# A change to a kernel

A Trainium2 kernel in raw Bass. Each change is traced through the code before it is run; then its result is given, and at the end why.

## The inputs

From the reference program:

~~~python
kernel_name = 'mk_macaron_d1_jaxref_r4_6a38c8'
~~~

The reference program's inputs, by name, type and shape:

~~~text
L0_attn_resid: float32 [2, 1024, 1024]
L0_attn_Wq: float32 [1024, 1024]
L0_attn_Wk: float32 [1024, 256]
L0_attn_Wv: float32 [1024, 256]
L0_attn_Wo: float32 [1024, 1024]
L0_ffn_gate_w: float32 [8, 1024]
L0_ffn_base_w: float32 [1024, 1024]
L0_ffn_base_b: float32 [1024]
L0_ffn_lora_A: float32 [8, 16, 1024]
L0_ffn_lora_B: float32 [8, 1024, 16]
~~~

## The kernel

This version passes the check below. Parts that the changes do not touch are left out, as marked.

~~~python
from contextlib import ExitStack
import numpy as np
import concourse.bass as bass
from concourse import mybir
F32 = mybir.dt.float32
F32R = mybir.dt.float32r
BF16 = mybir.dt.bfloat16
U32 = mybir.dt.uint32
ALU = mybir.AluOpType
ACT = mybir.ActivationFunctionType
P = 128
B, T, D = 2, 1024, 1024
N = B * T
KC = D // P
NT = N // P
HALF = 512
NH, NKV, DH = 32, 8, 32
G = NH // NKV
NG = B * NKV
# ... lines 20 to 28 left out
def wait_apart(eng, sem, value, passed):
    eng.wait_ge(sem, value)
    eng.sem_inc(passed, 1)
# ... lines 32 to 39 left out
def ffn_stage(nc, name, x_src, x_dst, fw, base_b, consts, prep=None, attn=None):
    RAW = 4
    PIECE = KC * D // NT
    with ExitStack() as ctx:
        def sb(n, shape, dt):
            return ctx.enter_context(nc.sbuf_tensor(f"{name}_{n}", shape, dt))
        def sem(n):
            return ctx.enter_context(nc.semaphore(f"{name}_{n}"))
# ... lines 48 to 83 left out
        ps = ctx.enter_context(nc.psum_tensor(f"{name}_ps", [P, 8, HALF], F32))
# ... lines 85 to 90 left out
        items = ([("gate", 0), ("A", 0), ("B", 0)] + [("base", o) for o in range(KC)]) if prep else []
        EARLY = 2
        def raw_count(i):
            return 16 * sum(1 for j in range(i + 1) if j % RAW == i % RAW and items[j][0] != "B")
# ... lines 95 to 108 left out
        passed = sem("passed")
# ... lines 110 to 123 left out
        exp_done = sem("exp_done")
# ... lines 125 to 163 left out
        def _(sp):
# ... lines 165 to 174 left out
            for i, (kind, k) in enumerate(items):
# ... lines 176 to 191 left out
            sp.dma_start(half_bias[:], base_b.rearrange("(a n) -> a n", a=1).broadcast_to([P, D])).then_inc(bias_loaded, 16)
# ... lines 193 to 195 left out
            if prep:
                sp.wait_ge(w_lo_done, len(items))
# ... lines 198 to 200 left out
            def step(i, t, u, more):
# ... lines 202 to 208 left out
                if prep:
                    piece = bass.ds((4 * i + u) * PIECE, PIECE)
                    sp.wait_ge(wq_lo_done, 4 * i + (u + 1))
                    sp.dma_start(wq_raw[:, u % 2, :], prep["Wq"][bass.ds((2 * i + u // 2) * P, P), (u % 2) * PIECE:(u % 2 + 1) * PIECE]).then_inc(wq_loaded[u % 2], 16)
                    for part in range(2):
                        sp.dma_start(prep["copy"]["wt"][part][:, piece], flat(fw["wt"][part])[:, piece].bitcast(F32)).then_inc(copy_stored, 16)
# ... lines 215 to 237 left out
        def _(pe):
# ... lines 239 to 246 left out
            def turn_raw(i):
                kind, s = items[i][0], i % RAW
# ... lines 249 to 274 left out
            def base(t, par, half):
                pe.wait_ge(ffn_added, 2 * t + half + 1)
                cols = slice(half * HALF, (half + 1) * HALF)
                for c in range(KC):
                    split_products(pe, ffn_ps[:, half, :], hT_hi[:, par, c, :], hT_lo[:, par, c, :],
                                   wt_hi[:, c, cols], wt_lo[:, c, cols], c == 0, False)
# ... lines 281 to 283 left out
            def lora(t):
                pe.wait_ge(lowT_lo_done, t + 1)
                for half in range(2):
                    cols = slice(half * HALF, (half + 1) * HALF)
                    split_products(pe, ffn_ps[:, half, :], lowT_hi[:], lowT_lo[:], bt_hi[:, cols], bt_lo[:, cols],
                                   False, True).then_inc(ffn_done, 1)
            def project(t, u):
                par = u % 2
                pe.wait_ge(ctx_loaded[par], 32 * (t // 2) + 32)
                for half in range(2):
                    pe.wait_ge(wo_added, 2 * t + half + 1)
                    cols = slice(half * HALF, (half + 1) * HALF)
                    for c in range(KC):
                        last = split_products(pe, wo_ps[:, half, :], ctxT[:, par, 0, c, :], ctxT[:, par, 1, c, :],
                                              wo_hi[:, c, cols], wo_lo[:, c, cols], c == 0, c == KC - 1)
                    last.then_inc(wo_done, 1)
            if attn:
                pe.wait_ge(ctx_loaded[0], 32)
                pe.wait_ge(ctx_loaded[1], 32)
                for c in range(KC):
                    pe.wait_ge(w_lo_done, c + 1)
                    for t, banks in enumerate((wo_ps, ffn_ps)):
                        for half in range(2):
                            cols = slice(half * HALF, (half + 1) * HALF)
                            last = split_products(pe, banks[:, half, :], ctxT[:, t, 0, c, :], ctxT[:, t, 1, c, :],
                                                  wo_hi[:, c, cols], wo_lo[:, c, cols], c == 0, c == KC - 1)
# ... lines 310 to 318 left out
            for i in range(EARLY, len(items)):
                turn_raw(i)
            if prep:
                pe.wait_ge(w_lo_done, len(items))
# ... lines 323 to 337 left out
        def _(act):
            def high_weight(i):
                kind, k = items[i]
                act.wait_ge(raw_turned, i + 1)
                act.activation(weight_view(kind, k, 0), turned_view(i, kind), ACT.Copy,
                               scale=0.5 if kind == "base" else 1.0).then_inc(w_hi_done, 1)
            def high_hT(t, par):
                act.wait_ge(h_turned, t + 1)
                act.activation(hT_hi[:, par, :, :], hT_ps, ACT.Copy).then_inc(hT_hi_done, 1)
# ... lines 347 to 350 left out
            if attn:
                for k in range(KC):
                    act.wait_ge(wo_loaded[k % len(wo_raw)], 16 * (k // len(wo_raw) + 1))
                    act.activation(wo_hi[:, k, :], wo_raw[k % len(wo_raw)], ACT.Copy).then_inc(w_hi_done, 1)
# ... lines 355 to 359 left out
            for i in range(EARLY, len(items)):
                high_weight(i)
            deviation(1)
            def step(i, t, u, more):
                act.wait_ge(route, ROUTE * t + 3)
                act.activation(expgap[:], gap[:], ACT.Exp).then_inc(exp_done, 1)
# ... lines 366 to 369 left out
                act.activation(lowT_hi[:], lowT_ps, ACT.Copy).then_inc(lowT_hi_done, 1)
                if more >= 2:
                    deviation(t + 2)
                if prep:
                    act.wait_ge(wq_loaded[u % 2], (2 * i + u // 2) * 16 + 16)
                    act.activation(wq_piece(0, i, u), wq_raw[:, u % 2, :], ACT.Copy).then_inc(wq_hi_done, 1)
            run_tiles(act, step)
        @block.vector
        def _(dve):
            def low_weight(i):
                kind, k = items[i]
# ... lines 381 to 390 left out
            def layer_norm(i, t, u):
                x = x_ring[:, u % 4, :]
                if attn is None:
# ... lines 394 to 396 left out
                for half in range(2):
                    dve.bn_stats(stats[:, half, :], x[:, half * HALF:(half + 1) * HALF]).then_inc(ln_step, 1)
                wait_apart(dve, ln_step, 4 * t + 2, passed)
                dve.bn_aggr(mv[:], stats[:, :, :].rearrange("p a b -> p (a b)")).then_inc(ln_step, 1)
                dve.wait_ge(std_ready, t + 1)
                dve.reciprocal(rstd[:], std[:]).then_inc(ln_step, 1)
# ... lines 403 to 409 left out
            def routing(t):
                logits = gl_ps[:, ER:ER + E]
                wait_apart(dve, gl_done, t + 1, passed)
                dve.max(top[:], logits).then_inc(route, 1)
                wait_apart(dve, route, ROUTE * t + 1, passed)
# ... lines 415 to 418 left out
                dve.wait_ge(exp_done, t + 1)
                dve.tensor_scalar(onep[:], expgap[:], 1.0, None, ALU.add).then_inc(route, 1)
                dve.wait_ge(route, ROUTE * t + 5)
                dve.reciprocal(w1[:], onep[:]).then_inc(route, 1)
# ... lines 423 to 431 left out
                dve.tensor_tensor(low_s[:].rearrange("p (e r) -> p e r", r=R),
                                  gl_ps[:, 0:ER].rearrange("p (e r) -> p e r", r=R),
                                  w_full[:].broadcast_to([P, E, R]), ALU.mult).then_inc(low_ready, 1)
            def add_projection(i, t, u, banks=wo_ps):
                x_wait(dve, i, u)
                for half in range(2):
                    cols = slice(half * HALF, (half + 1) * HALF)
                    dve.wait_ge(wo_done, 2 * t + half + 1)
                    dve.tensor_tensor(x_ring[:, u % 4, cols], banks[:, half, :], x_ring[:, u % 4, cols],
# ... lines 441 to 456 left out
            for i in range(EARLY, len(items)):
                low_weight(i)
            layer_norm(0, 1, 1)
            def step(i, t, u, more):
# ... lines 461 to 470 left out
                for half in range(2):
                    cols = slice(half * HALF, (half + 1) * HALF)
                    dve.wait_ge(ffn_done, 2 * t + (half + 2))
                    dve.tensor_tensor(x_ring[:, u, cols], ffn_ps[:, half, :], x_ring[:, u, cols],
                                      ALU.add).then_inc(ffn_added, 1)
            run_tiles(dve, step)
def qkv_stage(nc, x_src, wq, w, consts, scr):
    NCH = T // HALF
    TC = HALF // P
    KV = NKV * DH
    WRAW = 4
    NO = KC + KV // P
    with ExitStack() as ctx:
        def sb(n, shape, dt):
            return ctx.enter_context(nc.sbuf_tensor(f"qkv_{n}", shape, dt))
        def sem(n):
            return ctx.enter_context(nc.semaphore(f"qkv_{n}"))
# ... lines 488 to 491 left out
        hT_hi = sb("hT_hi", [P, NCH, KC, HALF], F32R)
        hT_lo = sb("hT_lo", [P, NCH, KC, HALF], F32R)
# ... lines 494 to 502 left out
        rot = sb("rot", [P, 2, HALF], F32)
        rope = sb("rope", [P, 2, HALF], F32)
        rope_hi = sb("rope_hi", [P, 2, HALF], F32R)
        rope_lo = sb("rope_lo", [P, 2, HALF], F32R)
        v_out = sb("v_out", [P, 2, KV], F32)
        ident = sb("ident", [P, P], F32)
        ps = ctx.enter_context(nc.psum_tensor("qkv_ps", [P, 8, HALF], F32))
# ... lines 510 to 512 left out
        passed = sem("passed")
# ... lines 514 to 544 left out
        def _(sp):
# ... lines 546 to 553 left out
            for j in range(KC):
                if j >= WRAW:
                    sp.wait_ge(wkv_lo_done, j - WRAW + 1)
                for cols, src in ((slice(0, KV), w["Wk"]), (slice(KV, 2 * KV), w["Wv"])):
                    sp.dma_start(wkv_raw[:, j % WRAW, cols], src[j * P:(j + 1) * P, :]).then_inc(wkv_loaded[j % WRAW], 16)
# ... lines 559 to 562 left out
        def _(pe):
# ... lines 564 to 582 left out
            def step(b, ch, more):
                pe.wait_ge(hT_lo_done, b * (NCH * TC) + ((ch + 1) * TC + 1))
                for o in range(NO):
# ... lines 586 to 590 left out
                    cols = slice((o % KC) * P, (o % KC + 1) * P)
                    for c in range(KC):
                        last = split_products(pe, ps[:, 2 + g % 4, :], wh[:, c, cols], wl[:, c, cols],
# ... lines 594 to 597 left out
                for s in range(TC):
                    t = ch * TC + s
                    pe.wait_ge(v_copied, b * (NCH * TC) + (t + 1))
                    for c in range(KC):
                        tok = slice(s * P, (s + 1) * P)
# ... lines 603 to 607 left out
        def _(act):
# ... lines 609 to 611 left out
            def high_hT(b, t):
                tile = b * (NCH * TC) + t
                act.wait_ge(h_turned, tile + 2)
                act.activation(hT_hi[:, (t // TC) % NCH, :, (t % TC) * P:(t % TC + 1) * P], hT_ps, ACT.Copy).then_inc(hT_hi_done, 1)
            def high_out(b, g):
                act.wait_ge(rope_done, b * (NCH * NO) + (g + 3))
                act.wait_ge(out_stored[g % 2], b * (NCH * NO * 16) + (g // 2) * 32 + 16)
                act.activation(rope_hi[:, g % 2, :], rope[:, g % 2, :], ACT.Copy).then_inc(hi_done, 1)
            def store_out(b, g):
                ch, o = g // NO, g % NO
                cols = slice(ch * HALF, (ch + 1) * HALF)
                act.wait_ge(hi_done, b * (NCH * NO) + (g + 1))
                act.wait_ge(lo_done, b * (NCH * NO) + (g + 3))
                for part, buf in enumerate((rope_hi, rope_lo)):
                    q_group = scr[("q_hi", "q_lo")[part]][bass.ds(b * NKV + o % KC, 1), ch, :, :]
                    rows = q_group.rearrange("n r t -> (n r) t") if o < KC \
                        else k_rows[part][bass.ds(b * KV + (o - KC) * P, P), cols]
                    act.dma_start(rows, buf[:, g % 2, :].bitcast(F32)).then_inc(out_stored[g % 2], 16)
            def store_v(b, t):
                act.wait_ge(v_copied, b * (NCH * TC) + (t + 3))
                dst = scr["v"][bass.ds(b * NKV, NKV), t * P:(t + 1) * P, :].rearrange("n t d -> t n d")
                act.dma_start(dst, v_out[:, t % 2, :].rearrange("p (n d) -> p n d", d=DH)).then_inc(v_stored[t % 2], 16)
# ... lines 634 to 637 left out
            for j in range(KC):
                act.wait_ge(wkv_loaded[j % WRAW], 32 * (j // WRAW + 1))
                act.activation(wkv_hi[:, j, :], wkv_raw[:, j % WRAW, :], ACT.Copy).then_inc(wkv_hi_done, 1)
            def step(b, ch, more):
# ... lines 642 to 655 left out
                for s in range(TC):
                    t = ch * TC + s
                    act.wait_ge(v_done, b * (NCH * TC) + (t + 2))
                    act.wait_ge(v_stored[t % 2], b * (NCH * TC * 8) + (t // 2) * 16 + 16)
                    act.activation(v_out[:, t % 2, :], ps[:, 6 + t % 2, 0:KV], ACT.Copy).then_inc(v_copied, 1)
                    store_v(b, t)
            run_chunks(act, step)
            for s in range(2):
                act.wait_ge(out_stored[s], B * NCH * NO * 16 + 16)
                act.wait_ge(v_stored[s], B * NCH * TC * 8 + 16)
        @block.gpsimd
        def _(pool):
            pool.memset(eps[:], EPS).then_inc(eps_set, 1)
            for j in range(KC):
                pool.wait_ge(wkv_hi_done, j + 1)
                pool.tensor_tensor(wkv_lo[:, j, :], wkv_raw[:, j % WRAW, :], wkv_hi[:, j, :].bitcast(F32),
                                   ALU.subtract).then_inc(wkv_lo_done, 1)
            pool.wait_ge(const_loaded, CONSTS)
            def low_part(b, g):
                pool.wait_ge(hi_done, b * (NCH * NO) + (g + 1))
                pool.tensor_tensor(rope_lo[:, g % 2, :], rope[:, g % 2, :], rope_hi[:, g % 2, :].bitcast(F32),
                                   ALU.subtract).then_inc(lo_done, 1)
            with pool.Fori(0, B, 1) as b:
                for g in range(NCH * NO):
                    cols = slice((g // NO) * HALF, (g // NO + 1) * HALF)
                    pool.wait_ge(swapped, b * (NCH * NO) + (g + 1))
                    pool.tensor_tensor(rot[:, g % 2, :], rot[:, g % 2, :], sin[:, cols], ALU.mult).then_inc(sin_done, 1)
                    if g % NO >= 1:
                        low_part(b, g - 1)
                    if g % NO == NO - 1:
                        low_part(b, g)
        @block.vector
        def _(dve):
            def layer_norm(b, t):
                tile = b * (NCH * TC) + t
                x = x_ring[:, t % 2, :]
                dve.wait_ge(x_loaded[t % 2], b * (NCH * TC * 8) + 16 * (t // 2 + 1))
                for half in range(2):
                    dve.bn_stats(stats[:, half, :], x[:, half * HALF:(half + 1) * HALF]).then_inc(ln_step, 1)
                wait_apart(dve, ln_step, 4 * tile + 2, passed)
                dve.bn_aggr(mv[:], stats[:, :, :].rearrange("p a b -> p (a b)")).then_inc(ln_step, 1)
                dve.wait_ge(std_ready, tile + 1)
                dve.reciprocal(rstd[:], std[:]).then_inc(ln_step, 1)
                dve.wait_ge(ln_step, 4 * tile + 4)
                dve.wait_ge(h_turned, tile + 1)
                dve.tensor_scalar(h[:], x, mv[:, 0:1], rstd[:, 0:1], ALU.subtract, ALU.mult).then_inc(h_ready, 1)
            def low_hT(b, t):
                at = (slice(None), (t // TC) % NCH, slice(None), slice((t % TC) * P, (t % TC + 1) * P))
                dve.wait_ge(hT_hi_done, b * (NCH * TC) + (t + 1))
                dve.tensor_tensor(hT_lo[at], hT_ps, hT_hi[at].bitcast(F32), ALU.subtract).then_inc(hT_lo_done, 1)
            def rope_sum(b, g):
                dve.wait_ge(sin_done, b * (NCH * NO) + (g + 1))
                dve.wait_ge(cos_done, b * (NCH * NO) + (g + 5))
                dve.tensor_tensor(rope[:, g % 2, :], rope[:, g % 2, :], rot[:, g % 2, :], ALU.add).then_inc(rope_done, 1)
            swap = [(i + DH // 2) % DH for i in range(DH)]
            for t in range(TC):
                layer_norm(0, t)
                low_hT(0, t)
            dve.wait_ge(const_loaded, CONSTS)
            def step(b, ch, more):
                cols = slice(ch * HALF, (ch + 1) * HALF)
                for o in range(NO):
                    g = ch * NO + o
                    bank = ps[:, 2 + g % 4, :]
                    if more and o % 2 == 0 and o // 2 < TC:
                        layer_norm(b, (ch + 1) * TC + o // 2)
                    dve.wait_ge(proj_done, b * (NCH * NO) + (g + 1))
                    wait_apart(dve, rope_done, b * (NCH * NO) + (g + 1), passed)
                    dve.stream_shuffle(rot[:, g % 2, :], bank, swap).then_inc(swapped, 1)
                    dve.wait_ge(lo_done, b * (NCH * NO) + (g + 1))
                    dve.tensor_tensor(rope[:, g % 2, :], bank, cos[:, cols], ALU.mult).then_inc(cos_done, 1)
                    if o >= 1:
                        rope_sum(b, g - 1)
                    if more and o % 2 == 1 and o // 2 < TC:
                        low_hT(b, (ch + 1) * TC + o // 2)
                rope_sum(b, ch * NO + NO - 1)
            run_chunks(dve, step)
def attention_stage(nc, consts, scr, fw, copy):
    NQ = T // P
    QH = NQ // 2
    RING = 3
    SLOTS = 3
# ... lines 738 to 744 stand in the diff
    ROW_LOADS = 2 * 16
    SCALE = float(DH) ** -0.5
    with ExitStack() as ctx:
        def sb(n, shape, dt):
            return ctx.enter_context(nc.sbuf_tensor(f"at_{n}", shape, dt))
        def sem(n):
            return ctx.enter_context(nc.semaphore(f"at_{n}"))
        qs = sb("qs", [KROWS + 2, RING, 2, G, HALF], F32R)
        ks = sb("ks", [KROWS + 2, RING, T], F32R)
        vs = sb("vs", [P, RING, NQ, DH], F32)
        ones = sb("ones", [P, DH], F32)
        probs = sb("probs", [P, PROBS, G, HALF], F32)
        row_max = sb("row_max", [P, 2, G, QH], F32)
        part_max = sb("part_max", [P, G, QH], F32)
        neg_hi = sb("neg_hi", [G * QH, 2, P], F32R)
# ... lines 760 to 766 stand in the diff
        ctx_lo = sb("ctx_lo", [P, 2, HALF], F32R)
        ps = ctx.enter_context(nc.psum_tensor("at_ps", [P, 8, HALF], F32))
        slot_ps = [ps[:, b, :] for b in range(SLOTS)]
        score_ps = [ps[:, SLOTS + b, :] for b in range(BANKS)]
        ctx_ps = ps[:, 6, :]
        sum_ps = ps[:, 7, :]
        stacks_loaded = [sem(f"stacks_loaded{r}") for r in range(RING)]
        passed = sem("passed")
        const_loaded = sem("const_loaded")
        const_ready = sem("const_ready")
        fw_loaded = sem("fw_loaded")
        slot_filled = sem("slot_filled")
        slot_read = sem("slot_read")
        neg_hi_done = sem("neg_hi_done")
        rows_loaded = [sem(f"rows_loaded{h}") for h in range(2)]
        scores_done = sem("scores_done")
# ... lines 783 to 789 stand in the diff
        chi_done = sem("chi_done")
        clo_done = sem("clo_done")
        ctx_stored = [sem(f"ctx_stored{h}") for h in range(2)]
        units = [(half, j) for half in range(2) for j in range(QH * (half + 1))]
        NU = len(units)
        LAST = {QH - 1: 0, NU - 1: 1}
        def queries(u):
            half, j = units[u]
            return max(half * HALF, j * P), (half + 1) * HALF
        diagonal = [u for u in range(NU) if queries(u)[0] == units[u][1] * P]
        rows = [("row", i, g, c) for i in range(NQ) for c in range(i // QH + 1) for g in range(G)]
        at_a = QH * G + G
        first = rows[:at_a] + [("turn", 0)] + rows[at_a:]
        TURN_B = ("turn", 1)
        def row_keys(i, c):
            return min(HALF, (i + 1) * P - c * HALF)
        weight = [row_keys(it[1], it[3]) + 60 if it[0] == "row" else 150 for it in first]
        room = [queries(u)[1] - queries(u)[0] + 150 for u in range(NU)]
        places = [[] for _ in range(NU)]
        done, at = 0.0, 0
        for it, wgt in zip(first, weight):
            while at < NU - 1 and sum(room[:at + 1]) / sum(room) < (done + wgt / 2) / sum(weight):
                at += 1
            places[at].append(it)
            done += wgt
        assert len(places[0]) >= SLOTS
        places[0].insert(SLOTS - 1, TURN_B)
        SEQ = len(first) + 1
        PRE = len(first)
        def place_items(u, more):
            if not more:
                return [(0, TURN_B)] if u == 0 else []
            start = sum(len(pl) for pl in places[:u])
            return [(start + x, it) for x, it in enumerate(places[u])]
        def position(item, more):
            return next(p for u in range(NU) for p, it in place_items(u, more) if it == item)
        def ahead(n, nm, u, more):
            if u + AHEAD < NU:
                return n, nm, u + AHEAD
            return (n + 1, (nm + 1) % RING, u + AHEAD - NU) if more else None
        q_src = [scr[k].rearrange("n h (g d) t -> n d (h g) t", d=DH) for k in ("q_hi", "q_lo")]
        def first_step_over(n):
            return not isinstance(n, int) or n > 0
        block = ctx.enter_context(nc.Block())
        def steps(eng, step):
            step(0, 0, 0, 2)
            loops = (NG - 2) // RING
            with eng.Fori(0, loops, 1) as i:
                for r in range(RING):
                    step(RING * i + (r + 1), (r + 1) % RING, i + (r + 2) // RING, 2 if NG - 1 - RING * loops >= 2 else 1)
            for n in range(RING * loops + 1, NG):
                step(n, n % RING, (n + 1) // RING, min(NG - 1 - n, 2))
        @block.sync
        def _(sp):
            for dst, k in ((ident, "identity"), (score_mask, "score_mask")):
                sp.dma_start(dst[:], consts[k]).then_inc(const_loaded, 16)
            def load(n, nm):
                one = bass.ds(n, 1)
                for row, part in enumerate((0, 0, 1)):
                    sp.dma_start(qs[row * DH:(row + 1) * DH, nm, :, :, :].rearrange("p h g t -> p (h g) t").bitcast(F32),
                                 q_src[part][one, :, :, :].rearrange("n d g t -> (n d) g t")).then_inc(stacks_loaded[nm], 16)
                for row, part in enumerate(("k_hi", "k_lo", "k_hi")):
                    sp.dma_start(ks[row * DH:(row + 1) * DH, nm, :].bitcast(F32),
                                 scr[part][one, :, :].rearrange("n d t -> (n d) t")).then_inc(stacks_loaded[nm], 16)
                sp.dma_start(vs[:, nm, :, :],
                             scr["v"][one, :, :].rearrange("n (j p) d -> p (n j) d", p=P)).then_inc(stacks_loaded[nm], 16)
            def load_rows(nm, half, q):
                sp.wait_ge(slot_read, q + (SLOTS + 1))
                for row, src in enumerate((neg_hi, neg_lo)):
                    dst = qs[KROWS + row:KROWS + row + 1, nm, half, :, :].rearrange("p g t -> p (g t)")
                    sp.dma_start(dst.bitcast(F32), src[:, half, :].bitcast(F32)).then_inc(rows_loaded[half], 16)
            def store(n, half):
                sp.wait_ge(clo_done, 2 * n + (half + 3))
                b, kv = n // NKV, n % NKV
                for buf, name in ((ctx_hi, "ctx_hi"), (ctx_lo, "ctx_lo")):
                    dst = scr[name][bass.ds(b * NQ + half * QH, QH), bass.ds(kv, 1), :, :].rearrange("t k p n -> p (t k) n")
                    sp.dma_start(dst, buf[:, half, :].bitcast(F32).rearrange("p (t n) -> p t n", n=P)).then_inc(ctx_stored[half], 16)
            load(0, 0)
            load(1, 1)
            load_rows(0, 0, at_a)
            for key in ("ag", "bt"):
                for part in range(2):
                    sp.dma_start(flat(fw[key][part]).bitcast(F32), copy[key][part]).then_inc(fw_loaded, 16)
            def step(n, nm, _, more):
                load_rows(nm, 1, SEQ * n + (PRE + position(TURN_B, more)))
                if more >= 2:
                    sp.wait_ge(unit_done, NU * n + PROBS)
                    load(n + 2, (nm + 2) % RING)
                for part in range(2):
                    sp.dma_start(flat(fw["wt"][part])[:, bass.ds(n * PIECE, PIECE)].bitcast(F32),
                                 copy["wt"][part][:, bass.ds(n * PIECE, PIECE)]).then_inc(fw_loaded, 16)
                if more:
                    load_rows((nm + 1) % RING, 0, SEQ * n + (PRE + position(("turn", 0), more)))
                if first_step_over(n):
                    store(n - 1, 1)
                store(n, 0)
            steps(sp, step)
            store(NG - 1, 1)
            for half in range(2):
                sp.wait_ge(ctx_stored[half], 32 * NG + 16)
            sp.wait_ge(fw_loaded, 16 * (4 + 2 * NG))
        @block.gpsimd
        def _(pool):
            pool.memset(ones[:], 1.0).then_inc(const_ready, 1)
            pool.sem_inc(clo_done, 2)
            def mask(n, u):
                tile = probs[:, u % PROBS, :, 0:P]
                wait_apart(pool, exp_done, NU * G * n + (G * (u + 1) + BANKS), passed)
# ... lines 898 to 904 stand in the diff
                pool.wait_ge(chi_done, 2 * n + (half + 1))
                pool.tensor_tensor(ctx_lo[:, half, :], ctxn[:, half, :], ctx_hi[:, half, :].bitcast(F32),
                                   ALU.subtract).then_inc(clo_done, 1)
            for u in range(AHEAD):
                mask(0, u)
            def step(n, nm, _, more):
                for u in range(NU):
                    a = ahead(n, nm, u, more)
                    if a and a[2] in diagonal:
                        mask(a[0], a[2])
                    if first_step_over(n) and u == 4:
                        divide(n - 1, 1)
                    if first_step_over(n) and u == 6:
                        low(n - 1, 1)
                    if u == 9:
                        divide(n, 0)
                    if u == 11:
                        low(n, 0)
            steps(pool, step)
            divide(NG - 1, 1)
# ... lines 925 to 931 stand in the diff
            pe.wait_ge(const_ready, 2)
            pe.wait_ge(const_loaded, 32)
            def slot_item(it, nm, q, slot, all_read=False):
                pe.wait_ge(slot_read, q + (SLOTS if all_read else 1))
                out = slot_ps[slot]
                if it[0] == "turn":
                    pe.transpose(out[0:G * QH, 0:P], row_max[:, it[1], :, :].rearrange("p g q -> p (g q)"),
                                 ident[:]).then_inc(slot_filled, 1)
                    return
                _, i, g, c = it
                keys = row_keys(i, c)
                pe.matmul(out[:, 0:keys], qs[0:KROWS, nm, i // QH, g, (i % QH) * P:(i % QH + 1) * P],
                          ks[0:KROWS, nm, c * HALF:c * HALF + keys], start=True, stop=True).then_inc(slot_filled, 1)
            def scores(n, nm, u, g):
                half, j = units[u]
                a, z = queries(u)
                if j == 0 and g == 0:
                    pe.wait_ge(rows_loaded[half], ROW_LOADS * n + (ROW_LOADS + 16))
                pe.wait_ge(exp_done, NU * G * n + (u * G + g + 1))
                pe.matmul(score_ps[(u * G + g) % BANKS][:, 0:z - a], ks[:, nm, j * P:(j + 1) * P], qs[:, nm, half, g, a - half * HALF:z - half * HALF],
                          start=True, stop=True).then_inc(scores_done, 1)
            def products(n, nm, u):
                half, j = units[u]
                a, z = queries(u)
                at = slice(a - half * HALF, z - half * HALF)
                if u in diagonal:
# ... lines 958 to 964 stand in the diff
                        last = pe.matmul(bank[g * DH:(g + 1) * DH, at], stat, probs[:, u % PROBS, g, 0:z - a],
                                         start=j == 0, stop=u in LAST)
                last.then_inc(unit_done, 1)
            pe.wait_ge(stacks_loaded[0], LOADS)
            for q, it in enumerate(first):
                slot_item(it, 0, q, q % SLOTS)
            for u in range(AHEAD):
                for g in range(G):
                    scores(0, 0, u, g)
            def step(n, nm, turns, more):
                for u in range(NU):
                    items = place_items(u, more)
                    a = ahead(n, nm, u, more)
                    cut = [0, len(items) // 4, len(items) // 2, 3 * len(items) // 4, len(items)]
                    for g in range(G):
                        if a:
                            scores(*a, g)
                        for p, it in items[cut[g]:cut[g + 1]]:
                            if it == first[0]:
                                pe.wait_ge(stacks_loaded[(nm + 1) % RING], turns * LOADS + LOADS)
                            slot_item(it, (nm + 1) % RING, SEQ * n + (PRE + p), (PRE + SEQ * nm + p) % SLOTS, not more)
                    products(n, nm, u)
            steps(pe, step)
        @block.scalar
        def _(act):
            def negative(n, half, q, slot):
                act.wait_ge(slot_filled, q + 1)
                act.wait_ge(rows_loaded[half], ROW_LOADS * n + 16)
                act.activation(neg_hi[:, half, :], slot_ps[slot][0:G * QH, 0:P], ACT.Copy, scale=-1.0).then_inc(neg_hi_done, 1)
            def exps(n, u, g):
                a, z = queries(u)
                if g == 0:
                    act.wait_ge(unit_done, NU * n + (u + 1))
                act.wait_ge(scores_done, NU * G * n + (u * G + g + 1))
                act.activation(probs[:, u % PROBS, g, 0:z - a], score_ps[(u * G + g) % BANKS][:, 0:z - a], ACT.Exp,
                               scale=SCALE).then_inc(exp_done, 1)
            def copy_chunk(n, half):
# ... lines 1002 to 1009 stand in the diff
                act.activation(ctx_hi[:, half, :], ctxn[:, half, :], ACT.Copy).then_inc(chi_done, 1)
            negative(0, 0, at_a, at_a % SLOTS)
            for u in range(AHEAD):
                for g in range(G):
                    exps(0, u, g)
            def step(n, nm, _, more):
                for u in range(NU):
                    items = place_items(u, more)
                    a = ahead(n, nm, u, more)
                    cut = [0, len(items) // 4, len(items) // 2, 3 * len(items) // 4, len(items)]
                    for g in range(G):
                        if a:
                            exps(a[0], a[2], g)
                        for p, it in items[cut[g]:cut[g + 1]]:
                            if it[0] == "turn":
                                negative(n if it[1] else n + 1, it[1], SEQ * n + (PRE + p), (PRE + SEQ * nm + p) % SLOTS)
                    if u in LAST:
                        copy_chunk(n, LAST[u])
                    if first_step_over(n) and u == 5:
                        high(n - 1, 1)
                    if u == 10:
                        high(n, 0)
            steps(act, step)
            high(NG - 1, 1)
        @block.vector
        def _(dve):
            dve.memset(ks[KROWS:KROWS + 2, :, :].bitcast(F32), 1.0).then_inc(const_ready, 1)
            dve.wait_ge(const_loaded, 32)
            def slot_item(it, n, q, slot):
                if it[0] == "turn":
                    dve.wait_ge(neg_hi_done, 2 * n + (it[1] + 1))
                    dve.scalar_tensor_tensor(neg_lo[:, it[1], :], slot_ps[slot][0:G * QH, 0:P], -1.0,
                                             neg_hi[:, it[1], :].bitcast(F32), ALU.mult, ALU.subtract).then_inc(slot_read, 1)
                    return
                _, i, g, c = it
                keys = row_keys(i, c)
                src = slot_ps[slot][:, 0:keys]
                half, tile = i // QH, i % QH
                own = slice(tile, tile + 1)
                whole = c == half
                mask = score_mask[:, T - keys:T] if whole else score_mask[:, 0:keys]
                out = row_max[:, half, g, own] if whole else part_max[:, g, own]
                if c:
                    dve.wait_ge(slot_read, q + (SLOTS - G + 1))
# ... lines 1054 to 1078 stand in the diff
    raw = {k: ins["L0_ffn_" + k] for k in ("gate_w", "base_w", "lora_A", "lora_B")}
    base_b = ins["L0_ffn_base_b"]
    attn_w = {k: ins["L0_attn_" + k] for k in ("Wk", "Wv")}
    x1 = nc.dram_tensor("x1", (N, D), F32).ap()
    scr = {k: nc.dram_tensor(f"scr_{k}", shape, dt).ap() for k, shape, dt in (
        ("q_hi", (NG, T // HALF, G * DH, HALF), F32), ("q_lo", (NG, T // HALF, G * DH, HALF), F32),
        ("k_hi", (NG, DH, T), F32), ("k_lo", (NG, DH, T), F32), ("v", (NG, T, DH), F32),
        ("ctx_hi", (NT, NKV, P, P), F32), ("ctx_lo", (NT, NKV, P, P), F32))}
    copy = {k: [nc.dram_tensor(f"copy_{k}_{part}", (P, n), F32).ap() for part in ("hi", "lo")]
            for k, n in (("wt", KC * D), ("ag", KC * (ER + E)), ("bt", D))}
    with ExitStack() as ctx:
        wq = [ctx.enter_context(nc.sbuf_tensor(f"wq_{part}", [P, KC, D], F32R)) for part in ("hi", "lo")]
        with ExitStack() as inner:
            fw = ffn_weights(nc, inner, "f1")
            ffn_stage(nc, "f1", x, x1, fw, base_b, consts, prep={"wq": wq, "Wq": ins["L0_attn_Wq"], "copy": copy, **raw})
        qkv_stage(nc, x1, wq, attn_w, consts, scr)
    with ExitStack() as ctx:
        fw = ffn_weights(nc, ctx, "f2")
        attention_stage(nc, consts, scr, fw, copy)
        ffn_stage(nc, "f2", x1, y, fw, base_b, consts,
                  attn={"wo": ins["L0_attn_Wo"], "ctx_hi": scr["ctx_hi"], "ctx_lo": scr["ctx_lo"]})
def shape_constants():
    f = np.float32
    idx = np.arange(0, DH, 2, dtype=f) / f(DH)
    freq = f(1.0 / (2.0 * np.pi)) * np.power(f(500000.0), -idx)
    factor, lo, hi, length = 32.0, 1.0, 4.0, 2048
    scaled = np.where(freq < f(lo / length), freq / f(factor), freq)
    smooth = np.clip((f(length) * freq - f(lo)) / f(hi - lo), f(0), f(1))
    mid = (freq >= f(lo / length)) & (freq <= f(hi / length))
    freq = np.where(mid, (f(1) - smooth) * (freq / f(factor)) + smooth * freq, scaled).astype(f)
    phase = f(2.0 * np.pi) * np.arange(T, dtype=f)[None, :] * freq[:, None]
    sign = np.concatenate([-np.ones(DH // 2, f), np.ones(DH // 2, f)])[:, None]
    cos = np.tile(np.cos(phase), (2, 1)).astype(f)
    sin = (np.tile(np.sin(phase), (2, 1)) * sign).astype(f)
    above = np.triu(np.full((P, P), NEG, f), 1)
    score_mask = np.zeros((P, T), f)
    score_mask[:, T - P:] = above
    return {"identity": np.eye(P, dtype=f), "expert": np.tile(np.arange(E, dtype=f), (P, 1)),
            "rope_cos": np.tile(cos, (P // DH, 1)), "rope_sin": np.tile(sin, (P // DH, 1)),
            "score_mask": score_mask}
def kernel(**inputs):
    import concourse.bacc as bacc
    from concourse.bass_utils import run_bass_kernel_spmd
    nc = bacc.Bacc("TRN2", target_bir_lowering=False, num_devices=1)
    arrays, ins, consts = {}, {}, {}
    for group, named in ((ins, inputs), (consts, shape_constants())):
        for k, a in named.items():
            a = np.ascontiguousarray(a)
            arrays["in_" + k] = a
            group[k] = nc.dram_tensor("in_" + k, a.shape, mybir.dt.from_np(a.dtype), kind="ExternalInput").ap()
    out = nc.dram_tensor("out_x", (B, T, D), F32, kind="ExternalOutput").ap()
    build(nc, ins, consts, out)
    r = run_bass_kernel_spmd(nc, [arrays], core_ids=[0])
    return r.results[0]["out_x"]
~~~

## The check

Each version is built for the chip and then run in the instruction-level simulator with its race detector on. The run must end, and the outputs must be finite and agree with the reference within bounds. A version can fail by a data race, a semaphore race, a deadlock, NaN or inf, wrong values, a read of memory that it has not written, or a refusal by the build. The simulator fills memory that was never written with NaN and refuses most reads of bytes that still belong to an earlier tile.

## Change 1, to the kernel above

~~~diff
--- before.py
+++ after.py
@@ -738,7 +738,6 @@
     BANKS = 3
     PROBS = 4
     AHEAD = 2
-    PIECES = 4
     KROWS = 3 * DH
     LOADS = 7 * 16
     PIECE = KC * D // NG
@@ -760,7 +759,8 @@
         neg_lo = sb("neg_lo", [G * QH, 2, P], F32R)
         score_mask = sb("score_mask", [P, T], F32)
         ident = sb("ident", [P, P], F32)
-        sums = sb("sums", [P, HALF], F32)
+        sumT = sb("sumT", [P, HALF // DH, DH], F32)
+        recipT = sb("recipT", [P, HALF // DH, 1], F32)
         recip = sb("recip", [P, HALF], F32)
         ctxn = sb("ctxn", [P, 2, HALF], F32)
         ctx_hi = sb("ctx_hi", [P, 2, HALF], F32R)
@@ -783,7 +783,8 @@
         exp_done = sem("exp_done")
         mask_done = sem("mask_done")
         unit_done = sem("unit_done")
-        sum_copied = sem("sum_copied")
+        sum_read = sem("sum_read")
+        recipT_done = sem("recipT_done")
         ctx_copied = sem("ctx_copied")
         recip_done = sem("recip_done")
         mult_done = sem("mult_done")
@@ -898,7 +899,7 @@
                 pool.affine_select(out=tile, in_=tile, compare_op=ALU.is_ge, fill=0.0, base=0,
                                    pattern=[[0, G], [1, P]], channel_multiplier=-1).then_inc(mask_done, 1)
             def divide(n, half):
-                pool.wait_ge(recip_done, 2 * PIECES * n + (PIECES * (half + 1) + 1))
+                pool.wait_ge(recip_done, 2 * n + (half + 2))
                 pool.wait_ge(ctx_copied, 2 * n + (half + 2))
                 pool.tensor_tensor(ctxn[:, half, :], ctxn[:, half, :], recip[:], ALU.mult).then_inc(mult_done, 1)
             def low(n, half):
@@ -925,7 +926,7 @@
             low(NG - 1, 1)
         @block.tensor
         def _(pe):
-            for count, start in ((slot_read, SLOTS), (exp_done, BANKS), (unit_done, PROBS), (sum_copied, 1),
+            for count, start in ((slot_read, SLOTS), (exp_done, BANKS), (unit_done, PROBS), (sum_read, 1), (recipT_done, 1),
                                  (ctx_copied, 1), (recip_done, 1), (mult_done, 1), (rows_loaded[0], 16),
                                  (rows_loaded[1], 16), (ctx_stored[0], 16), (ctx_stored[1], 16)):
                 pe.sem_inc(count, start)
@@ -958,7 +959,7 @@
                     pe.wait_ge(mask_done, len(diagonal) * n + (diagonal.index(u) + 1))
                 else:
                     pe.wait_ge(exp_done, NU * G * n + (G * (u + 1) + BANKS))
-                for bank, stat, copied in ((ctx_ps, vs[:, nm, j, :], ctx_copied), (sum_ps, ones[:], sum_copied)):
+                for bank, stat, copied in ((ctx_ps, vs[:, nm, j, :], ctx_copied), (sum_ps, ones[:], sum_read)):
                     if j == 0:
                         pe.wait_ge(copied, 2 * n + (half + 1))
                     for g in range(G):
@@ -1002,8 +1003,6 @@
                 act.wait_ge(unit_done, NU * n + (PROBS + (QH, NU)[half]))
                 act.wait_ge(clo_done, 2 * n + (half + 1))
                 act.activation(ctxn[:, half, :], ctx_ps, ACT.Copy).then_inc(ctx_copied, 1)
-                act.wait_ge(recip_done, 2 * PIECES * n + (PIECES * half + 1))
-                act.activation(sums[:], sum_ps, ACT.Copy).then_inc(sum_copied, 1)
             def high(n, half):
                 act.wait_ge(mult_done, 2 * n + (half + 2))
                 act.wait_ge(ctx_stored[half], 32 * n + 16)
@@ -1054,25 +1053,29 @@
                 wait_apart(dve, slot_filled, q + 1, passed)
                 dve.tensor_tensor_reduce(out=src, in0=src, in1=mask, scale=1.0, scalar=part_max[:, g, own] if c else -3.0e38,
                                          op0=ALU.add, op1=ALU.max, accum_out=out).then_inc(slot_read, 1)
-            def reciprocal(n, half, piece):
-                cols = slice(piece * (HALF // PIECES), (piece + 1) * (HALF // PIECES))
-                if piece == 0:
-                    dve.wait_ge(sum_copied, 2 * n + (half + 2))
-                    dve.wait_ge(mult_done, 2 * n + (half + 1))
-                dve.reciprocal(recip[:, cols], sums[:, cols]).then_inc(recip_done, 1)
+            def reciprocal(n, half):
+                chunk = 2 * n + (half + 1)
+                dve.wait_ge(recipT_done, chunk)
+                wait_apart(dve, unit_done, NU * n + (PROBS + (QH, NU)[half]), passed)
+                dve.transpose(sumT[:].rearrange("p c n -> p (c n)"), sum_ps).then_inc(sum_read, 1)
+                dve.wait_ge(recip_done, chunk)
+                dve.wait_ge(sum_read, chunk + 1)
+                dve.reciprocal(recipT[:], sumT[:, :, 0:1]).then_inc(recipT_done, 1)
+                dve.wait_ge(mult_done, chunk)
+                wait_apart(dve, recipT_done, chunk + 1, passed)
+                dve.transpose(recip[:], recipT[:].broadcast_to([P, HALF // DH, DH])).then_inc(recip_done, 1)
             for q, it in enumerate(first):
                 slot_item(it, 0, q, q % SLOTS)
             def step(n, nm, _, more):
                 for u in range(NU):
                     for p, it in place_items(u, more):
                         slot_item(it, n if it == TURN_B else n + 1, SEQ * n + (PRE + p), (PRE + SEQ * nm + p) % SLOTS)
-                    if first_step_over(n) and u < PIECES:
-                        reciprocal(n - 1, 1, u)
-                    if 5 <= u < 5 + PIECES:
-                        reciprocal(n, 0, u - 5)
+                    if first_step_over(n) and u == 1:
+                        reciprocal(n - 1, 1)
+                    if u == 5:
+                        reciprocal(n, 0)
             steps(dve, step)
-            for piece in range(PIECES):
-                reciprocal(NG - 1, 1, piece)
+            reciprocal(NG - 1, 1)
 def build(nc, ins, consts, out):
     x = ins["L0_attn_resid"].rearrange("b t d -> (b t) d")
     y = out.rearrange("b t d -> (b t) d")
~~~

### Trace

1. The hunks, in order.
- `PIECES` is removed.
- SBUF `sums` goes. `sumT` [P, 16, 32] and `recipT` [P, 16, 1] arrive.
- Semaphore `sum_copied` goes. `sum_read` and `recipT_done` arrive.
- Pool `divide` waits for `recip_done` at `2 * n + (half + 2)`.
- The PE starting increments set `sum_read` and `recipT_done` to 1.
- PE `products` guards `sum_ps` with `sum_read`.
- ACT `copy_chunk` loses the `recip_done` wait and the copy of `sum_ps`.
- DVE `reciprocal` becomes transpose, reciprocal, transpose. Its calls move to `u == 1` for chunk (n-1, 1), to `u == 5` for chunk (n, 0), and once after the steps.

2. Values. The stationary `ones` is [P, 32], so rows 32g to 32g+31 of `sum_ps` all hold the same sum for head g. The Trainium skill's VectorE page says the DVE transpose works on independent 32×32 blocks. Hence `sumT[32g+a, c, b]` = sum(g, 32c+a) for every b, and column 0 suffices. `recipT[32g+a, c]` is its reciprocal. Transposing the broadcast gives `recip[32g+b, 32c+a]` = 1/sum(g, 32c+a). That is the layout that `divide` multiplies by, so the arithmetic holds.

3. Operands. `sum_ps` is fp32 [128, 512] in one bank (bank 7), read by DVE, which may read PSUM. All outputs are SBUF fp32. The second transpose has a [P, 16, 32] step-0 input against a [P, 512] output; the element counts agree at 512 per partition. Whether the builder also compares the two shapes cannot be told from the printed lines. `sumT` is the same size as the removed `sums`, and `recipT` adds 64 bytes per partition, so a space sum is not needed.

4. Does each reuse inside `reciprocal` have a wait? For chunk 1, `recipT_done` >= 1 is met by the starting increment; later it orders the previous read of `sumT`. `unit_done` >= 4 + 4 = 8 means units 0 to 3 are complete. `sum_read` >= 2 follows this chunk's first transpose. `recip_done` >= 1 covers the previous read of `recipT`. `mult_done` >= 1 covers the previous read of `recip`. `recipT_done` >= 2 follows this chunk's reciprocal. Each DVE read-after-write has a semaphore, which is what the skill's VectorE page requires since DRAIN does not make such a read safe. `divide(0, 0)` waits for `recip_done` >= 2, which is one start plus one chunk. The counts close.

5. What does removing the ACT copy change? Previously ACT freed `sum_ps` in `copy_chunk`, called at ACT's `u in LAST`, that is u = 3 and u = 11. Now the only increment of `sum_read` beyond the start is the DVE transpose, placed in the DVE stream. The question is whether the DVE reaches it before PE needs the bank.

6. The units. With QH = 4 (`NQ` = 8), `units` is (0,0) to (0,3) at indices 0 to 3, then (1,0) to (1,7) at 4 to 11, so NU = 12. Unit 4 is (1, 0), so j == 0. In `products(0, 0, 4)` the line `pe.wait_ge(copied, 2 * n + (half + 1))` for `sum_ps` demands `sum_read` >= 2. The start gives 1. The second increment is the transpose in `reciprocal(0, 0)`.

7. Where does the DVE issue that transpose? In `step` each u first runs `for p, it in place_items(u, more): slot_item(...)`, and only afterwards `if u == 5: reciprocal(n, 0)`. So all slot items of u = 0 to 5 come before it in DVE order. A row item waits for `slot_filled` at q + 1, and a turn item waits for ACT's `neg_hi_done`, which itself follows `slot_filled`.

8. Where does PE issue the items of u = 5? PE's step runs, for each u, its scores and slot items, then `products(n, nm, u)`. The items of u = 5 come after `products(..., 4)`. PE is held inside `products(..., 4)` by the `sum_read` wait, so those items are not issued.

9. Is the list of u = 5 empty, which would remove the dependency? `first` has 48 rows and one turn. The weights are 6080 for i = 0 to 3, 15232 for i = 4 to 7, and 150 for the turn: 21462 in all. The rooms are 662, 534, 406, 278 for units 0 to 3, then five of 662, then 534, 406 and 278: 6408 in all. Unit 5 covers fractions 2542/6408 to 3204/6408, weights of about 8514 to 10731. No item weighs more than 572, so several midpoints fall there. `places[5]` is not empty, and step 0 has `more` = 2, so the full list is used.

10. Can `slot_filled` reach the needed value by another route? Its only printed increments are in PE's `slot_item`: 49 from the prelude, then one per placed item. A u = 5 item has q = 49 + p and needs 49 + p + 1. PE has issued only the items through u = 4, which leaves the count one short for the first u = 5 item. ACT does not increment `slot_filled`. Freeing slots does not help, since PE is stopped at a different wait.

11. The cycle at n = 0: PE in `products(0, 0, 4)` waits for `sum_read` = 2. The DVE would supply it after its u = 5 slot items. Those wait for `slot_filled`, which PE raises after `products(0, 0, 4)`. Both queues wait in order, so no timing breaks the cycle.

12. The other call has the same shape. At step n >= 1, `products(n, nm, 0)` waits for `sum_read` >= 2n + 1, which includes chunk (n-1, 1). The DVE does `reciprocal(n - 1, 1)` only after the u = 1 items, which PE issues after `products(n, nm, 0)`. Unit 1 covers weights of about 2217 to 4005 and holds four rows with i = 2, so it too is not empty. This second cycle lies behind the first.

13. Weighing. Values, counts and bank use close. The shape pair of the second transpose leaves a small possibility of a build refusal. The cycle of step 11 occurs in the first attention step on every schedule. The forecast is that the run stops there with PE and DVE waiting on each other.

Verdict before the run: it deadlocks (chance of passing: 4 in 100).

### Result

The version deadlocked.

~~~text
DeadlockException: Deadlock detected!
simulate(): machine quiescent with 44 timeline(s) still parked — deadlock:
  core 0 I-10079: parked on SemWait { wait: SyncWait { sync_type: semaphore, id: 179, ant_name: Some("at_slot_filled"), wait_mode: sem_ge_imm, wait_value: Some(72), wait_reg: None }, receive_overhead_ns: 11 }
  core 0 I-4935: parked on SemWait { wait: SyncWait { sync_type: semaphore, id: 194, ant_name: Some("at_clo_done"), wait_mode: sem_ge_imm, wait_value: Some(3), wait_reg: None }, receive_overhead_ns: 0 }
  core 0 I-5264: parked on SemWait { wait: SyncWait { sync_type: semaphore, id: 185, ant_name: Some("at_exp_done"), wait_mode: sem_ge_imm, wait_value: Some(39), wait_reg: None }, receive_overhead_ns: 8 }
  core 0 I-5853: parked on SemWait { wait: SyncWait { sync_type: semaphore, id: 188, ant_name: Some("at_sum_read"), wait_mode: sem_ge_imm, wait_value: Some(2), wait_reg: None }, receive_overhead_ns: 29 }
  core 0 I-5876: parked on DeviceAcquir
~~~

## Trying a fix

Steps 11 and 12 found it. The message shows PE at `at_sum_read` 2 in `products(0, 0, 4)` and the DVE at `at_slot_filled` 72, the first u = 5 item (q = 71). Each transpose must precede the slot items that PE issues behind its wait, so both calls move one unit earlier.

~~~diff
--- before.py
+++ after.py
@@ -1071,7 +1071,7 @@
                     for p, it in place_items(u, more):
                         slot_item(it, n if it == TURN_B else n + 1, SEQ * n + (PRE + p), (PRE + SEQ * nm + p) % SLOTS)
-                    if first_step_over(n) and u == 1:
+                    if first_step_over(n) and u == 0:
                         reciprocal(n - 1, 1)
-                    if u == 5:
+                    if u == 4:
                         reciprocal(n, 0)
             steps(dve, step)
~~~

PE issues the u = 0 and u = 4 items before the guarded products, so the DVE can finish them and free `sum_ps`. The `mult_done` waits now come earlier, yet Pool reaches those divides without the blocked products. Counts and space stay unchanged. A race or wrong value that the deadlock hid is the remaining risk, and it weighs modestly. Chance of passing: 87 in 100.

The patched version passed the check.

The pass confirms that calling the transposes at `u == 0` and `u == 4` removes the deadlock (the patched version was not run on a chip). It cures the fault and keeps the change whole. It gives up one unit of slack: items of units 1 and 5 now stand behind the waits in `reciprocal`, `mult_done` included. Calling it before the slot items at `u == 1` and `u == 5` would give the same DVE order. The two moves were not tested separately.

## Why change 1 failed

The rule that decides the case comes from the code: a wait cannot be met when its only missing increment stands, in another in-order queue, behind work that the waiting queue issues after that wait. Before the change ACT freed `sum_ps` in `copy_chunk` at units 3 and 11, behind no later unit's items. The waits are unsatisfiable on any schedule, which the Trainium skill's page on debugging hangs names as a cause of hangs, so a chip would hang too (not run).

The trace in hindsight. Steps 6 to 11 decided it, and they hold. Step 12 is too broad in "At step n >= 1": at n = NG - 1, `more` is 0 and `place_items` gives nothing for unit 1, so that cycle is absent there. For the earlier steps it stands, unreached in the failing run; the patched version lacks it, since `reciprocal(n - 1, 1)` now precedes the unit 1 items. Step 3's open doubt on the shapes of the second transpose is settled: the failing version was built and reached the simulator, and the patched version passed with the same line.

To carry over. When the release of a buffer, here a PSUM bank, moves to another engine or to another place in its order, compare its place in that engine's order with the wait of the engine that needs the buffer: check that no earlier item there needs work which the waiting engine issues after that wait.
